# A change to a kernel

A Trainium2 kernel in raw Bass. Each change is traced through the code before it is run; then its result is given, and at the end why.

## The inputs

From the reference program:

~~~python
kernel_name = 'mk_hybrid_d1_jaxref_r8_39ab5f'
~~~

The reference program's inputs, by name, type and shape:

~~~text
L0_attn_a_content: float32 [4, 1024, 128]
L0_attn_a_Wq: float32 [128, 128]
L0_attn_a_Wk: float32 [128, 128]
L0_attn_a_Wv: float32 [128, 128]
L0_attn_b_w_qkv: float32 [384, 128]
L0_attn_b_w_out: float32 [128, 128]
L0_attn_b_b_out: float32 [128]
L0_ffn_router_w: float32 [128, 8]
L0_ffn_expert_bias: float32 [8]
L0_ffn_w1: float32 [8, 128, 128]
L0_ffn_w2: float32 [8, 128, 128]
L0_ffn_w3: float32 [8, 128, 128]
L0_ffn_sw1: float32 [128, 128]
L0_ffn_sw2: float32 [128, 128]
L0_ffn_sw3: float32 [128, 128]
~~~

## The kernel

This version passes the check below. Parts that the changes do not touch are left out, as marked.

~~~python
from contextlib import ExitStack
import numpy as np
import concourse.bass as bass
from concourse import mybir
F32 = mybir.dt.float32
BF16 = mybir.dt.bfloat16
ALU = mybir.AluOpType
ACT = mybir.ActivationFunctionType
AX = mybir.AxisListType
P = 128
B = 4
S = 1024
D = 128
HD = 8
NG = 4
GH = 4
GR = GH * HD
NT = S // P
# ... lines 19 to 24 stand in the diff
PARTS = 3
PR = 32
MAXROW = PARTS * PR
VW = (HD + 1) * GH
EPS = 1e-5
SCALE = float(HD) ** -0.5
DMA = 16
class Buffers:
    pass
def allocate(nc, ctx):
    m = Buffers()
    def sb(name, shape, dt=F32):
        return ctx.enter_context(nc.sbuf_tensor(name, shape, dt))
    m.x = sb("x", [P, TILES * D])
    m.attn = sb("attn", [P, TILES * D])
    m.ident = sb("ident", [P, P])
    m.w_q = sb("w_q", [P, 2, 2, D])
    m.w_v = sb("w_v", [P, D])
    m.w_out = sb("w_out", [P, D])
    m.b_out = sb("b_out", [P, D])
    m.rope = m.attn[:, 0:2 * S].rearrange("p (k s) -> p k s", k=2)
    m.w_router = sb("w_router", [P, E])
    m.e_bias = sb("e_bias", [P, E])
    m.w1 = sb("w1", [P, NE, D])
    m.w2 = sb("w2", [P, NE, D])
    m.w3 = sb("w3", [P, NE, D])
    m.gates = sb("gates", [P, TILES, NE])
# ... lines 52 to 60 stand in the diff
    m.room = m.probs[:, :, :, :].rearrange("p a h s -> p (a h s)")
    m.vg = sb("vg", [P, NG, NT, VW])
    m.causal = sb("causal", [P, P])
    m.w01 = sb("w01", [P, HD + 1])
    m.ps_one = ctx.enter_context(nc.psum_tensor("ps_one", [P, 2, CHUNK], F32))
    m.ps_two = ctx.enter_context(nc.psum_tensor("ps_two", [P, 2, 2 * CHUNK], F32))
    m.ps_sum = ctx.enter_context(nc.psum_tensor("ps_sum", [P, 2, CHUNK], F32))
    m.q_parts = nc.dram_tensor("q_parts", (B, PARTS, P, S), BF16, kind="Internal").ap()
    m.k_parts = nc.dram_tensor("k_parts", (B, PARTS, P, S), BF16, kind="Internal").ap()
    m.v_rows = nc.dram_tensor("v_rows", (B, NG, NT, P, GR), F32, kind="Internal").ap()
    return m
def tile_cols(tile):
    return bass.ds(tile * D, D)
def chunk_cols(chunk):
    return bass.ds(chunk * CHUNK, CHUNK)
# ... lines 76 to 107 stand in the diff
            pool.memset(m.expo[:, :], -0.5)
            pool.memset(m.vg[:, :, :, GR:VW], 1.0)
            pool.memset(m.gates[:, :, E:NE], 1.0)
            pool.wait_ge(cleared, 3)
            pool.affine_select(out=m.causal[:, :], in_=m.causal[:, :], compare_op=ALU.is_ge, fill=0.0,
                               base=0, pattern=[[1, P]], channel_multiplier=-1)
            pool.affine_select(out=m.ident[:, :], in_=m.ident[:, :], compare_op=ALU.not_equal, fill=1.0,
                               base=0, pattern=[[-1, P]], channel_multiplier=1)
# ... lines 116 to 125 stand in the diff
        return ctx.enter_context(nc.semaphore(f"{tag}_{name}"))
# ... lines 127 to 132 stand in the diff
    s.turned = sem("turned")
    s.xt_done = sem("xt_done")
# ... lines 135 to 299 stand in the diff
        def sem(name):
# ... lines 301 to 307 stand in the diff
        max_loaded = sem("max_loaded")
        t_filled = sem("t_filled")
        exp_done = sem("exp_done")
# ... lines 311 to 314 left out
        passed = sem("passed")
        passed_dve = sem("passed_dve")
# ... lines 317 to 324 left out
        block = ctx.enter_context(nc.Block())
# ... lines 326 to 346 left out
        def over_groups(eng, body):
            body(0, 0, n_groups, True)
            with eng.Fori(0, B - 1) as b:
                for g in range(1, NG):
                    body(b, g, NG, False)
                body(b + 1, 0, NG, False)
            for g in range(1, NG):
# ... lines 354 to 371 stand in the diff
                    sp.dma_start(m.qx[MAXROW + c:MAXROW + c + 1, g, :, :].rearrange("p h (t q) -> p (h t) q", q=P),
                                 mparts[:, c, :]).then_inc(max_loaded, DMA)
            def body(b, g, n_left, first):
                n = b * NG + g
# ... lines 376 to 386 stand in the diff
        def _(pool):
            def split_max(n, count, first=False):
                hold(pool, two_read, count, passed)
# ... lines 390 to 393 left out
                pool.tensor_tensor(left[:, :], turned_max[:, :], mparts[:, 0, :], ALU.subtract).then_inc(split, 1)
# ... lines 395 to 397 left out
                pool.tensor_tensor(mparts[:, 2, :], left[:, :], mparts[:, 1, :], ALU.subtract).then_inc(split, 1)
            def body(b, g, n_left, first):
                n = b * NG + g
                for jj, j in enumerate(order):
                    if masked_after:
                        pool.wait_ge(exp_done, (n * STEPS + jj * GH + GH) * 2)
                        if not (first and jj < 2):
                            pool.wait_ge(pv_done, n * STEPS + 4 * (jj - 1))
                        pool.tensor_tensor(pdiag[:, jj % 2, :, :], m.probs[:, jj % 4, :, j * P:(j + 1) * P],
                                           m.causal[:, :].unsqueeze(1).to_broadcast([P, GH, P]),
                                           ALU.mult).then_inc(masked, 1)
                    if jj == 5 and n_left >= 2:
                        done = min(STEPS - NT + 2, scores_beside(n_left)) + (0 if first else 1) + 1
                        split_max(n + 1, uses_before(n, n_left, first) + done)
# ... lines 412 to 414 left out
        def _(act):
            def copy_sums(n, half):
                act.wait_ge(pv_done, (n + 1) * STEPS - 2 * (1 - half))
                act.activation(sums[:, half * CHUNK:(half + 1) * CHUNK], m.ps_sum[:, half, :],
                               ACT.Copy).then_inc(o_copied, 1)
            def body(b, g, n_left, first):
                n = b * NG + g
                for jj in range(NT):
                    if not (first and jj < 4):
                        act.wait_ge(pv_done, n * STEPS + 4 * (jj - 3))
                    for hh in range(GH):
                        for half in range(2):
                            act.wait_ge(t_filled, (n * STEPS + jj * GH + hh) * 2 + half + 1)
                            act.activation(m.probs[:, jj % 4, hh, half * CHUNK:(half + 1) * CHUNK],
                                           m.ps_one[:, half, :], ACT.Exp, scale=SCALE).then_inc(exp_done, 1)
                        if not first and (jj, hh) in ((0, 2), (1, 0)):
                            copy_sums(n - 1, jj)
            over_groups(act, body)
            for half in range(2):
                copy_sums(n_groups - 1, half)
        @block.vector
        def _(dve):
# ... lines 437 to 461 left out
            def body(b, g, n_left, first):
                n = b * NG + g
                for k, (_, kind, v) in enumerate(uses(n_left, first)):
                    count, slot = uses_before(n, n_left, first) + k, (slot_of(g, first) + k) % 2
                    if kind == "score":
                        ahead, hh, i = score_step(v)
                        take_max((g + ahead) % 2, hh, i, slot, count)
                    elif kind == "sums":
                        finish(n - 1, *((b, g - 1) if g else (b - 1, NG - 1)), slot, count)
                    else:
                        copy_max(slot, count, n + 1)
# ... lines 473 to 480 left out
        def _(pe):
# ... lines 482 to 501 left out
            def weigh(n, g, jj, quarter, first):
# ... lines 503 to 519 left out
                for k, (kind, q0, q1) in enumerate(pieces):
                    rows = HD if kind == "diagonal" else HD + 1
                    for hh in range(GH):
                        w = m.w01[:, :] if kind == "ones" else m.vg[:, g, j, hh:hh + GH * (rows - 1) + 1:GH]
                        src = pdiag[:, jj % 2, hh, :] if kind == "diagonal" else m.probs[:, jj % 4, hh, q0:q1]
                        last = pe.matmul(m.ps_sum[32 * hh:32 * hh + rows, half, q0 - half * CHUNK:q1 - half * CHUNK],
                                         w, src, start=jj == 0 and quarter % 2 == 0 and k == 0,
                                         stop=jj == NT - 1 and k == len(pieces) - 1, skip_group_check=True)
                last.then_inc(pv_done, 1)
            def body(b, g, n_left, first):
# ... lines 530 to 540 left out
                for step in range(STEPS):
                    jj, hh = divmod(step, GH)
                    exponents(jj, hh, 0)
                    while k < len(todo) and todo[k][0] == step:
                        _, kind, v = todo[k]
                        count, slot = uses_before(n, n_left, first) + k, (slot_of(g, first) + k) % 2
                        if kind == "score":
                            ahead, sh, i = score_step(v)
                            sg = (g + ahead) % NG
                            if sh == 0 and i == 0:
                                pe.wait_ge(group_loaded[sg], DMA * LOADS * (b + (g + ahead) // NG + 1))
# ... lines 552 to 563 left out
            for v in range(STEPS + NT):
                if v % STEPS == 0:
                    pe.wait_ge(group_loaded[v // STEPS], DMA * LOADS)
# ... lines 567 to 572 left out
            for quarter in range(4):
                weigh(n_groups - 1, NG - 1, NT - 1, quarter, False)
            turn_sums(n_groups - 1, uses_in_all % 2, uses_in_all)
# ... lines 576 to 620 stand in the diff
        s = norm_semaphores(nc, ctx, f"{layer}r")
        kept = sem("kept")
        scored, taken = sem("scored"), sem("taken")
        step, exped, ranked = sem("step"), sem("exped"), sem("ranked")
        room = m.room[:, B * S:]
        def scratch(n):
            return room[:, n * TILES * E:(n + 1) * TILES * E].rearrange("p (t e) -> p t e", e=E)
        logits, prob, sel, eq, rank, hot, sel2, hot2 = (scratch(n) for n in range(8))
        small = room[:, 8 * TILES * E:8 * TILES * E + 4 * TILES].rearrange("p (k t) -> p k t", k=4)
# ... lines 630 to 673 stand in the diff
            def chain(ins):
# ... lines 675 to 681 stand in the diff
            chain(dve.tensor_reduce(small[:, 1, :], prob, AX.X, ALU.add))
            chain(dve.reciprocal(small[:, 1, :], small[:, 1, :]))
            chain(dve.tensor_tensor(prob, prob, wide(1), ALU.mult))
            bias = m.e_bias[:, :].unsqueeze(1).to_broadcast([P, TILES, E])
            chain(dve.tensor_tensor(sel, prob, bias, ALU.add))
            dve.wait_ge(ranked, E)
# ... lines 688 to 697 left out
def experts(nc, m, xt_all, layer, out):
    last_layer = out is not None
    with ExitStack() as ctx:
        def sem(name):
            return ctx.enter_context(nc.semaphore(f"{layer}e_{name}"))
        h_done = sem("h_done")
        s_done = sem("s_done")
        a_done = sem("a_done")
        y_done = sem("y_done")
        acc_done = sem("acc_done")
# ... lines 708 to 713 stand in the diff
        silu = room[:, 0:1024].rearrange("p (k n) -> p k n", k=2)
        hid = room[:, 1024:2048].rearrange("p (k n) -> p k n", k=2)
        acc = room[:, 2048:3072].rearrange("p (k n) -> p k n", k=2)
        gate = room[:, 3072:3072 + 2 * CT * NE].rearrange("p (k t e) -> p k t e", k=2, t=CT)
        block = ctx.enter_context(nc.Block())
        gates_flat = m.gates[:, :, :].rearrange("p t e -> p (t e)")
        @block.tensor
        def _(pe):
# ... lines 722 to 727 left out
            def output(b, k):
                e = k % NE
                pe.wait_ge(a_done, b * (2 * NE) + k + 1)
                if k >= 2:
                    pe.wait_ge(acc_done, (b * (2 * NE) + k - 1) * CT)
                for t in range(CT):
                    last = pe.matmul(m.ps_one[:, k % 2, t * D:(t + 1) * D], hid[:, k % 2, t * P:(t + 1) * P],
                                     m.w2[:, e, :], start=True, stop=True, skip_group_check=True)
                last.then_inc(y_done, 1)
            with pe.Fori(0, B) as b:
# ... lines 738 to 742 left out
                pe.wait_ge(acc_done, (b + 1) * (2 * NE * CT))
        @block.scalar
        def _(act):
            with act.Fori(0, B) as b:
                for k in range(2 * NE):
                    act.wait_ge(h_done, b * (2 * NE) + k + 1)
                    act.activation(silu[:, k % 2, :], m.ps_two[:, k % 2, 0:CHUNK], ACT.Silu).then_inc(s_done, 1)
        @block.vector
        def _(dve):
            def begin(b, h):
# ... lines 753 to 755 left out
                dve.tensor_copy(acc[:, h, :], m.x[:, chunk_cols(chunk)]).then_inc(begun, 1)
                dve.tensor_copy(gate[:, h, :, :].rearrange("p t e -> p (t e)"),
                                gates_flat[:, bass.ds(chunk * (CT * NE), CT * NE)]).then_inc(begun, 1)
            def gather(b, k):
# ... lines 760 to 766 left out
                for t in range(CT):
                    part = acc[:, h, t * D:(t + 1) * D]
                    dve.scalar_tensor_tensor(part, m.ps_one[:, k % 2, t * D:(t + 1) * D], gate[:, h, t, e:e + 1],
                                             part, ALU.mult, ALU.add).then_inc(acc_done, 1)
                if e == NE - 1:
# ... lines 772 to 777 stand in the diff
                        begin(b, k // NE)
                    dve.wait_ge(s_done, b * (2 * NE) + k + 1)
                    dve.tensor_tensor(hid[:, k % 2, :], silu[:, k % 2, :], m.ps_two[:, k % 2, CHUNK:2 * CHUNK],
                                      ALU.mult).then_inc(a_done, 1)
# ... lines 782 to 784 left out
        if last_layer:
            @block.sync
            def _(sp):
                sp.sem_inc(acc_free, 2)
                rows = out.rearrange("b (h t p) d -> p b h t d", p=P, t=CT)
                with sp.Fori(0, B) as b:
                    for h in range(2):
                        sp.wait_ge(acc_done, (b * (2 * NE) + (h + 1) * NE) * CT)
                        sp.dma_start(rows[:, bass.ds(b, 1), h, :, :].rearrange("p b t d -> p (b t) d"),
                                     acc[:, h, :].rearrange("p (t d) -> p t d", t=CT)).then_inc(stored[h], DMA)
                        sp.wait_ge(stored[h], DMA * (b + 1))
                        sp.sem_inc(acc_free, 1)
def build(nc, a, out):
# ... lines 798 to 814 stand in the diff
def _layout(i):
    perm = np.arange(D).reshape(NG, GH, HD).transpose(0, 2, 1).reshape(-1)
    swap = np.roll(np.arange(D).reshape(NG, GH, HD), HD // 2, axis=2).transpose(0, 2, 1).reshape(-1)
# ... lines 818 to 829 left out
def _rope_tables():
    half = HD // 2
# ... lines 832 to 834 left out
    rows = np.stack([np.concatenate([cos, cos]), np.concatenate([-sin, sin])])
    rows = np.broadcast_to(rows[:, None, :, None, :], (2, NG, 2 * half, GH, S)).reshape(2, P, S)
# ... lines 837 to 848 left out
~~~

## The check

Each version is built for the chip and then run in the instruction-level simulator with its race detector on. The run must end, and the outputs must be finite and agree with the reference within bounds. A version can fail by a data race, a semaphore race, a deadlock, NaN or inf, wrong values, a read of memory that it has not written, or a refusal by the build. The simulator fills memory that was never written with NaN and refuses most reads of bytes that still belong to an earlier tile. The race detector takes semaphore waits and drains, with what follows from them, as order. Queue order serves between TensorE's matmuls and transposes, except in the row-tile case below; on another engine it does not order a compute instruction's write after an earlier compute instruction's read, whatever the distance. It also counts as data races, when nothing orders them, two engines on one PSUM bank and 32-partition quadrant, reads included; two matmuls from different row tiles of one tiling mode into one bank and quadrant; and two Pool instructions in which different Q7 cores both read or both write the same 16 partitions, the cores being counted from each operand's start partition. A wait on an engine's compute instruction covers its earlier compute instructions. Most reads of SBUF or PSUM bytes last written under another tensor's name are refused, padding included.

## Change 1, to the kernel above

~~~diff
--- before.py
+++ after.py
@@ -19,6 +19,7 @@
 TILES = B * NT
 CHUNK = 512
 CT = CHUNK // P
+CHUNKS = B * S // CHUNK
 HALVES = S // CHUNK
 E = 8
 NE = E + 1
@@ -52,9 +53,10 @@
     m.xn = sb("xn", [P, 2, CHUNK])
     m.xt = sb("xt", [P, 2, CHUNK])
     m.stats = sb("stats", [P, 2, CT, 6])
-    m.mv = sb("mv", [P, 2, CT, 2])
-    m.rstd = sb("rstd", [P, 2, CT])
-    m.expo = sb("expo", [P, CT])
+    m.mv_chunk = sb("mv_chunk", [P, 2, CT * 2])
+    m.mv = sb("mv", [P, TILES * 2])
+    m.rstd = sb("rstd", [P, TILES])
+    m.expo = sb("expo", [P, TILES])
     m.qx = sb("qx", [P, NG, GH, S], BF16)
     m.kx = sb("kx", [P, NG, GH, S], BF16)
     m.probs = sb("probs", [P, 4, GH, S])
@@ -76,32 +78,50 @@
 def hold(eng, sem, value, passed):
     eng.wait_ge(sem, value)
     eng.sem_inc(passed, 1)
+def over_chunks(eng, body, lead=0, start=0):
+    pairs = (CHUNKS - lead - start) // 2
+    def run(t, low, high):
+        body(t, low, lambda k: low + k >= 0 and high + k < CHUNKS)
+    for t in range(-lead, start):
+        run(t, t, t)
+    with eng.Fori(0, pairs) as i:
+        for h in range(2):
+            run(i * 2 + (start + h), start + h, start + h + 2 * pairs - 2)
+    for t in range(start + 2 * pairs, CHUNKS):
+        run(t, t, t)
+def moments(dve, m, s, chunk, h):
+    hold(dve, s.stats_kept, chunk, s.passed_dve)
+    for t in range(CT):
+        dve.bn_stats(m.stats[:, h, t, :], m.x[:, tile_cols(chunk * CT + t)]).then_inc(s.moments, 1)
+    hold(dve, s.moments, chunk * CT + CT, s.passed_dve)
+    for t in range(CT):
+        dve.bn_aggr(m.mv_chunk[:, h, t * 2:t * 2 + 2], m.stats[:, h, t, :]).then_inc(s.stats_done, 1)
+    hold(dve, s.stats_done, chunk * CT + CT, s.passed_dve)
+    dve.tensor_copy(m.mv[:, bass.ds(chunk * (CT * 2), CT * 2)], m.mv_chunk[:, h, :]).then_inc(s.stats_kept, 1)
 def setup(nc, m, a):
     with ExitStack() as ctx:
+        x_loaded = [ctx.enter_context(nc.semaphore(f"x_loaded{b}")) for b in range(B)]
         loaded = ctx.enter_context(nc.semaphore("loaded"))
         cleared = ctx.enter_context(nc.semaphore("cleared"))
         zeroed = ctx.enter_context(nc.semaphore("zeroed"))
+        s = norm_semaphores(nc, ctx, "s")
         block = ctx.enter_context(nc.Block())
         loads = [
-            (m.x[:, :].rearrange("p (t d) -> p t d", d=D), a["x"].rearrange("b (t p) d -> p (b t) d", p=P)),
             (m.w_q[:, 0, 0, :], a["a_wq"]),
             (m.w_q[:, 1, 0, :], a["a_wk"]),
             (m.w_v[:, :], a["a_wv"]),
-            (m.w_out[:, :], a["b_wout"]),
-            (m.b_out[:, :], a["b_bias"].partition_broadcast(P)),
-            (m.w_router[:, :], a["router"]),
-            (m.e_bias[:, :], a["e_bias"].partition_broadcast(P)),
         ]
-        for w, routed, shared in ((m.w1, "w1", "sw1"), (m.w3, "w3", "sw3"), (m.w2, "w2", "sw2")):
-            loads.append((w[:, 0:E, :], a[routed].rearrange("e i o -> i e o")))
-            loads.append((w[:, E, :], a[shared]))
         @block.sync
         def _(sp):
+            for b in range(B):
+                sp.dma_start(m.x[:, b * NT * D:(b + 1) * NT * D].rearrange("p (t d) -> p t d", d=D),
+                             a["x"][b, :, :].rearrange("(t p) d -> p t d", p=P)).then_inc(x_loaded[b], DMA)
             for out, src in loads:
                 sp.dma_start(out, src).then_inc(loaded, DMA)
             sp.wait_ge(loaded, DMA * len(loads))
         @block.gpsimd
         def _(pool):
+            pool.memset(m.kx[:, :, :, :].bitcast(F32), 0.0).then_inc(zeroed, 1)
             pool.memset(m.ident[:, :], 0.0).then_inc(cleared, 1)
             pool.memset(m.w01[:, :], 0.0).then_inc(cleared, 1)
             pool.memset(m.causal[:, :], 1.0).then_inc(cleared, 1)
@@ -116,10 +136,12 @@
             pool.memset(m.w01[:, HD:HD + 1], 1.0)
         @block.vector
         def _(dve):
-            dve.memset(m.qx[:, :, :, :], 0.0).then_inc(zeroed, 1)
-            dve.memset(m.kx[:, :, :, :], 0.0).then_inc(zeroed, 1)
+            dve.memset(m.qx[:, :, :, :].bitcast(F32), 0.0)
             dve.memset(m.ps_sum[:, :, :], 0.0)
-            dve.wait_ge(zeroed, 2)
+            for chunk in range(CHUNKS):
+                dve.wait_ge(x_loaded[chunk // HALVES], DMA)
+                moments(dve, m, s, chunk, chunk % 2)
+            dve.wait_ge(zeroed, 1)
             dve.memset(m.kx[MAXROW:MAXROW + PARTS, :, :, :], 1.0)
 def norm_semaphores(nc, ctx, tag):
     def sem(name):
@@ -127,6 +149,7 @@
     s = Buffers()
     s.moments = sem("moments")
     s.stats_done = sem("stats_done")
+    s.stats_kept = sem("stats_kept")
     s.shifted = sem("shifted")
     s.rstd_done = sem("rstd_done")
     s.xn_done = sem("xn_done")
@@ -135,165 +158,200 @@
     s.passed_dve = sem("passed_dve")
     s.passed_pool = sem("passed_pool")
     return s
-def norm_dve_moments(nc, dve, m, s, chunk, h):
+def norm_pool_rstd(pool, m, s):
+    pool.tensor_scalar(m.rstd[:, :], m.mv[:, 1:2 * TILES:2], EPS, 0.0, ALU.add, ALU.add).then_inc(s.shifted, 1)
+    pool.wait_ge(s.shifted, 1)
+    pool.tensor_tensor(m.rstd[:, :], m.rstd[:, :], m.expo[:, :], ALU.pow).then_inc(s.rstd_done, 1)
+def norm_dve_apply(dve, m, s, chunk, low):
+    if low <= 0:
+        dve.wait_ge(s.rstd_done, 1)
+    if low >= 2:
+        dve.wait_ge(s.turned, chunk - 1)
     for t in range(CT):
-        dve.bn_stats(m.stats[:, h, t, :], m.x[:, tile_cols(chunk * CT + t)]).then_inc(s.moments, 1)
-    hold(dve, s.moments, chunk * CT + CT, s.passed_dve)
-    for t in range(CT):
-        dve.bn_aggr(m.mv[:, h, t, :], m.stats[:, h, t, :]).then_inc(s.stats_done, 1)
-def norm_pool_rstd(nc, pool, m, s, chunk, h):
-    hold(pool, s.stats_done, chunk * CT + CT, s.passed_pool)
-    pool.tensor_scalar(m.rstd[:, h, :], m.mv[:, h, :, 1], EPS, 0.0, ALU.add, ALU.add).then_inc(s.shifted, 1)
-    pool.wait_ge(s.shifted, chunk + 1)
-    pool.tensor_tensor(m.rstd[:, h, :], m.rstd[:, h, :], m.expo[:, :], ALU.pow).then_inc(s.rstd_done, 1)
-def norm_dve_apply(nc, dve, m, s, chunk, h):
-    dve.wait_ge(s.stats_done, chunk * CT + CT)
-    dve.wait_ge(s.rstd_done, chunk + 1)
-    for t in range(CT):
-        dve.tensor_scalar(m.xn[:, h, t * P:(t + 1) * P], m.x[:, tile_cols(chunk * CT + t)],
-                          m.mv[:, h, t, 0:1], m.rstd[:, h, t:t + 1],
+        tile = chunk * CT + t
+        dve.tensor_scalar(m.xn[:, low % 2, t * P:(t + 1) * P], m.x[:, tile_cols(tile)],
+                          m.mv[:, bass.ds(tile * 2, 1)], m.rstd[:, bass.ds(tile, 1)],
                           ALU.subtract, ALU.mult).then_inc(s.xn_done, 1)
-def norm_pe_turn(nc, pe, m, s, chunk, h):
+def norm_pe_turn(pe, m, s, chunk, low):
+    h = low % 2
     pe.wait_ge(s.xn_done, chunk * CT + CT)
+    if low >= 2:
+        pe.wait_ge(s.xt_done, chunk - 1)
     for t in range(CT):
         last = pe.transpose(m.ps_one[:, h, t * P:(t + 1) * P], m.xn[:, h, t * P:(t + 1) * P], m.ident[:, :])
     last.then_inc(s.turned, 1)
-def over_chunks(eng, body):
-    with eng.Fori(0, B - 1) as b:
-        for h in range(2):
-            body(b * 2 + h, h, True)
-    for h in range(2):
-        body(2 * (B - 1) + h, h, h == 0)
-def project(nc, m, layer, weights):
+LOADS = 2 * PARTS * PARTS + 1
+def load_group(sp, m, b, g, group_loaded):
+    for p in range(PARTS):
+        for c in range(PARTS):
+            r = p * PR + c * HD
+            for dst, src, part in ((m.qx, m.q_parts, p), (m.kx, m.k_parts, c)):
+                rows = src[bass.ds(b, 1), part, g * GR:(g + 1) * GR, :]
+                sp.dma_start(dst[r:r + HD, g, :, :].rearrange("p h s -> p (h s)"),
+                             rows.rearrange("b (d h) s -> (b d) (h s)", h=GH)).then_inc(group_loaded[g], DMA)
+    sp.dma_start(m.vg[:, g, :, 0:GR],
+                 m.v_rows[bass.ds(b, 1), g, :, :, :].rearrange("b t p r -> p (b t) r")
+                 ).then_inc(group_loaded[g], DMA)
+def project(nc, m, layer, weights, later, group_loaded):
     rope = layer == "b"
     with ExitStack() as ctx:
         def sem(name):
             return ctx.enter_context(nc.semaphore(f"{layer}p_{name}"))
         s = norm_semaphores(nc, ctx, f"{layer}p")
         w_loaded = sem("w_loaded")
+        later_loaded = sem("later_loaded")
         qk_done = sem("qk_done")
         v_done = sem("v_done")
         v_copied = sem("v_copied")
-        turned_q = sem("turned_q")
+        product = sem("product")
         rotated = sem("rotated")
         high = sem("high")
         rest1 = sem("rest1")
         middle = sem("middle")
-        low = sem("low")
+        low_done = sem("low_done")
         stored = [sem(f"stored{h}") for h in range(2)]
         staging_free = sem("staging_free")
         room = m.room
-        rest = room[:, 0:1024]
-        prod_c, prod_s = room[:, 1024:2048], room[:, 2048:3072]
-        full = room[:, 3072:4096]
-        vbuf = room[:, 4096:5120].rearrange("p (h n) -> p h n", h=2)
-        pbuf = room[:, 5120:8192].bitcast(BF16).rearrange("p (h c n) -> p h c n", h=2, c=PARTS)
-        qk = m.ps_two[:, 0, :]
-        qk_swapped = m.ps_two[:, 1, :]
+        prod = room[:, 0:4096].rearrange("p (h k n) -> p h k n", h=2, k=2)
+        rest = room[:, 4096:6144].rearrange("p (h n) -> p h n", h=2)
+        vbuf = room[:, 6144:7168].rearrange("p (h n) -> p h n", h=2)
+        pbuf = room[:, 7168:10240].bitcast(BF16).rearrange("p (h c n) -> p h c n", h=2, c=PARTS)
+        USES = 2 if rope else 1
+        def source(h):
+            return prod[:, h, 0, :] if rope else m.ps_two[:, h, :]
         block = ctx.enter_context(nc.Block())
         @block.sync
         def _(sp):
             for out, src in weights:
                 sp.dma_start(out, src).then_inc(w_loaded, DMA)
+            for out, src in later:
+                sp.dma_start(out, src).then_inc(later_loaded, DMA)
             sp.sem_inc(staging_free, 2)
-            def body(b, h):
+            def store(b, h):
                 chunk = b * 2 + h
-                sp.wait_ge(low, chunk + 1)
-                sp.wait_ge(middle, chunk + 1)
-                for c in range(PARTS):
-                    for i, dst in enumerate((m.q_parts, m.k_parts)):
-                        out = dst[bass.ds(b, 1), c, :, h * CHUNK:(h + 1) * CHUNK].rearrange("b p n -> (b p) n")
-                        sp.dma_start(out, pbuf[:, h, c, i * CHUNK:(i + 1) * CHUNK]).then_inc(stored[h], DMA)
                 sp.wait_ge(v_copied, chunk + 1)
                 for t in range(CT):
                     out = m.v_rows[bass.ds(b, 1), :, h * CT + t, :, :].rearrange("b g p r -> p (b g) r")
                     sp.dma_start(out, vbuf[:, h, t * D:(t + 1) * D].rearrange("p (g r) -> p g r", g=NG)
                                  ).then_inc(stored[h], DMA)
+                for c, part_done in enumerate((high, middle, low_done)):
+                    sp.wait_ge(part_done, chunk + 1)
+                    for i, dst in enumerate((m.q_parts, m.k_parts)):
+                        out = dst[bass.ds(b, 1), c, :, h * CHUNK:(h + 1) * CHUNK].rearrange("b p n -> (b p) n")
+                        sp.dma_start(out, pbuf[:, h, c, i * CHUNK:(i + 1) * CHUNK]).then_inc(stored[h], DMA)
+            def release(b, h):
                 sp.wait_ge(stored[h], (b + 1) * (DMA * (2 * PARTS + CT)))
                 sp.sem_inc(staging_free, 1)
-            with sp.Fori(0, B) as b:
-                for h in range(2):
-                    body(b, h)
+            def pair(b, first=False):
+                store(b, 0)
+                if not first:
+                    release(b - 1, 1)
+                store(b, 1)
+                release(b, 0)
+            pair(0, first=True)
+            pair(1)
+            for g in range(3):
+                load_group(sp, m, 0, g, group_loaded)
+            with sp.Fori(0, B - 2) as b:
+                pair(b + 2)
+            release(B - 1, 1)
+            if later:
+                sp.wait_ge(later_loaded, DMA * len(later))
         @block.gpsimd
         def _(pool):
-            norm_pool_rstd(nc, pool, m, s, 0, 0)
-            def body(chunk, h, more):
-                if more:
-                    norm_pool_rstd(nc, pool, m, s, chunk + 1, 1 - h)
-                if rope:
-                    pool.wait_ge(turned_q, chunk * 2 + 2)
-                    pool.tensor_tensor(full, prod_c, prod_s, ALU.add).then_inc(rotated, 1)
-            over_chunks(pool, body)
+            norm_pool_rstd(pool, m, s)
+            def body(t, low, has):
+                if rope and has(2):
+                    chunk, h = t + 2, low % 2
+                    pool.wait_ge(product, chunk * 2 + 2)
+                    pool.tensor_tensor(prod[:, h, 0, :], prod[:, h, 0, :], prod[:, h, 1, :], ALU.add
+                                       ).then_inc(rotated, 1)
+                if has(0):
+                    h = low % 2
+                    pool.wait_ge(middle, t + 1)
+                    pool.tensor_tensor(pbuf[:, h, 2, :], rest[:, h, :], pbuf[:, h, 1, :], ALU.subtract
+                                       ).then_inc(low_done, 1)
+            over_chunks(pool, body, lead=2)
         @block.vector
         def _(dve):
-            norm_dve_moments(nc, dve, m, s, 0, 0)
-            norm_dve_apply(nc, dve, m, s, 0, 0)
-            def body(chunk, h, more):
-                if more:
-                    norm_dve_moments(nc, dve, m, s, chunk + 1, 1 - h)
-                dve.wait_ge(qk_done, chunk + 1)
-                source = qk
-                if rope:
-                    for n, (ps, out) in enumerate(((qk, prod_c), (qk_swapped, prod_s))):
-                        table = m.rope[:, n, h * CHUNK:(h + 1) * CHUNK].unsqueeze(1).to_broadcast([P, 2, CHUNK])
-                        dve.tensor_tensor(out.rearrange("p (i n) -> p i n", i=2),
-                                          ps.rearrange("p (i n) -> p i n", i=2), table,
-                                          ALU.mult).then_inc(turned_q, 1)
-                    source = full
-                if more:
-                    norm_dve_apply(nc, dve, m, s, chunk + 1, 1 - h)
-                dve.wait_ge(high, chunk + 1)
-                dve.tensor_tensor(rest, source, pbuf[:, h, 0, :], ALU.subtract).then_inc(rest1, 1)
-                dve.wait_ge(middle, chunk + 1)
-                dve.wait_ge(rest1, chunk + 1)
-                dve.tensor_tensor(pbuf[:, h, 2, :], rest, pbuf[:, h, 1, :], ALU.subtract).then_inc(low, 1)
-                dve.wait_ge(low, chunk + 1)
-            over_chunks(dve, body)
+            def body(t, low, has):
+                if has(3):
+                    norm_dve_apply(dve, m, s, t + 3, low + 3)
+                if rope and has(1):
+                    chunk, h = t + 1, (low + 1) % 2
+                    if low + 1 <= 0:
+                        dve.wait_ge(w_loaded, DMA * len(weights))
+                    if low + 1 >= 2:
+                        dve.wait_ge(rest1, chunk - 1)
+                    for n in range(2):
+                        dve.wait_ge(qk_done, chunk * 2 + n + 1)
+                        half = low + 1 & 1
+                        table = m.rope[:, n, half * CHUNK:(half + 1) * CHUNK].unsqueeze(1).to_broadcast([P, 2, CHUNK])
+                        dve.tensor_tensor(prod[:, h, n, :].rearrange("p (i n) -> p i n", i=2),
+                                          m.ps_two[:, n, :].rearrange("p (i n) -> p i n", i=2), table,
+                                          ALU.mult).then_inc(product, 1)
+                if has(0):
+                    h = low % 2
+                    dve.wait_ge(high, t + 1)
+                    if low >= 2:
+                        dve.wait_ge(low_done, t - 1)
+                    dve.tensor_tensor(rest[:, h, :], source(h), pbuf[:, h, 0, :], ALU.subtract).then_inc(rest1, 1)
+            over_chunks(dve, body, lead=3, start=2)
         @block.scalar
         def _(act):
-            def body(chunk, h, more):
-                act.wait_ge(s.turned, chunk + 1)
-                act.activation(m.xt[:, h, :], m.ps_one[:, h, :], ACT.Copy).then_inc(s.xt_done, 1)
-                act.wait_ge(staging_free, chunk + 1)
-                if rope:
-                    act.wait_ge(rotated, chunk + 1)
-                else:
-                    act.wait_ge(qk_done, chunk + 1)
-                act.activation(pbuf[:, h, 0, :], full if rope else qk, ACT.Copy).then_inc(high, 1)
-                act.wait_ge(v_done, chunk + 1)
-                act.activation(vbuf[:, h, :], m.ps_sum[:, h, :], ACT.Copy).then_inc(v_copied, 1)
-                act.wait_ge(rest1, chunk + 1)
-                act.activation(pbuf[:, h, 1, :], rest, ACT.Copy).then_inc(middle, 1)
-            over_chunks(act, body)
+            def body(t, low, has):
+                if has(3):
+                    h = (low + 3) % 2
+                    act.wait_ge(s.turned, t + 4)
+                    act.activation(m.xt[:, h, :], m.ps_one[:, h, :], ACT.Copy).then_inc(s.xt_done, 1)
+                if has(1):
+                    chunk, h = t + 1, (low + 1) % 2
+                    act.wait_ge(staging_free, chunk + 1)
+                    act.wait_ge(v_done, chunk + 1)
+                    act.activation(vbuf[:, h, :], m.ps_sum[:, h, :], ACT.Copy).then_inc(v_copied, 1)
+                    if rope:
+                        act.wait_ge(rotated, chunk + 1)
+                    else:
+                        act.wait_ge(qk_done, chunk + 1)
+                    act.activation(pbuf[:, h, 0, :], source(h), ACT.Copy).then_inc(high, 1)
+                if has(0):
+                    h = low % 2
+                    act.wait_ge(rest1, t + 1)
+                    act.activation(pbuf[:, h, 1, :], rest[:, h, :], ACT.Copy).then_inc(middle, 1)
+            over_chunks(act, body, lead=3)
         @block.tensor
         def _(pe):
-            pe.wait_ge(w_loaded, DMA * len(weights)) if weights else None
-            def body(chunk, h, more, first=False):
-                norm_pe_turn(nc, pe, m, s, chunk, h)
-                pe.wait_ge(s.xt_done, chunk + 1)
-                for t in range(CT):
-                    last = pe.matmul(m.ps_sum[:, h, t * D:(t + 1) * D], m.xt[:, h, t * P:(t + 1) * P],
-                                     m.w_v[:, :], start=True, stop=True, skip_group_check=True)
-                last.then_inc(v_done, 1)
-                if not first:
-                    pe.wait_ge(turned_q if rope else rest1, chunk * 2 if rope else chunk)
-                for swapped in range(2 if rope else 1):
-                    for i in range(2):
-                        last = pe.matmul(m.ps_two[:, swapped, i * CHUNK:(i + 1) * CHUNK],
-                                         m.w_q[:, i, swapped, :], m.xt[:, h, :], start=True, stop=True)
-                last.then_inc(qk_done, 1)
-            body(0, 0, True, first=True)
-            with pe.Fori(0, B - 1) as b:
-                body(b * 2 + 1, 1, True)
-                body(b * 2 + 2, 0, True)
-            body(2 * B - 1, 1, False)
-def attend(nc, m, layer):
+            def body(t, low, has):
+                if has(1):
+                    norm_pe_turn(pe, m, s, t + 1, low + 1)
+                if has(0):
+                    h = low % 2
+                    if weights and low <= 0:
+                        pe.wait_ge(w_loaded, DMA * len(weights))
+                    pe.wait_ge(s.xt_done, t + 1)
+                    for n in range(USES):
+                        slot = n if rope else h
+                        if rope and low >= 1:
+                            pe.wait_ge(product, t * 2 + n - 1)
+                        if not rope and low >= 2:
+                            pe.wait_ge(rest1, t - 1)
+                        for i in range(2):
+                            last = pe.matmul(m.ps_two[:, slot, i * CHUNK:(i + 1) * CHUNK],
+                                             m.w_q[:, i, n, :], m.xt[:, h, :], start=True, stop=True)
+                        last.then_inc(qk_done, 1)
+                    if low >= 2:
+                        pe.wait_ge(v_copied, t - 1)
+                    for k in range(CT):
+                        last = pe.matmul(m.ps_sum[:, h, k * D:(k + 1) * D], m.xt[:, h, k * P:(k + 1) * P],
+                                         m.w_v[:, :], start=True, stop=True, skip_group_check=True)
+                    last.then_inc(v_done, 1)
+            over_chunks(pe, body, lead=1, start=2)
+def attend(nc, m, layer, group_loaded):
     masked_after = layer == "a"
     n_groups = B * NG
     order = list(range(NT - 1, -1, -1))
     STEPS = NT * GH
     QUARTER = S // 4
-    LOADS = 2 * PARTS * PARTS + 1
     USES = STEPS + 2
     AHEAD = STEPS + 1 + NT
     with ExitStack() as ctx:
@@ -301,7 +359,6 @@
             return ctx.enter_context(nc.semaphore(f"{layer}t_{name}"))
         def sb(name, shape, dt=F32):
             return ctx.enter_context(nc.sbuf_tensor(f"{layer}t_{name}", shape, dt))
-        group_loaded = [sem(f"group_loaded{g}") for g in range(NG)]
         two_filled = sem("two_filled")
         two_read = sem("two_read")
         split = sem("split")
@@ -354,18 +411,6 @@
                 body(B - 1, g, NG - g, False)
         @block.sync
         def _(sp):
-            def load(b, g):
-                for p in range(PARTS):
-                    for c in range(PARTS):
-                        r = p * PR + c * HD
-                        for dst, src, part in ((m.qx, m.q_parts, p), (m.kx, m.k_parts, c)):
-                            rows = src[bass.ds(b, 1), part, g * GR:(g + 1) * GR, :]
-                            sp.dma_start(dst[r:r + HD, g, :, :].rearrange("p h s -> p (h s)"),
-                                         rows.rearrange("b (d h) s -> (b d) (h s)", h=GH)
-                                         ).then_inc(group_loaded[g], DMA)
-                sp.dma_start(m.vg[:, g, :, 0:GR],
-                             m.v_rows[bass.ds(b, 1), g, :, :, :].rearrange("b t p r -> p (b t) r")
-                             ).then_inc(group_loaded[g], DMA)
             def maxima(n, g):
                 sp.wait_ge(split, 4 * n + 4)
                 for c in range(PARTS):
@@ -376,11 +421,9 @@
                 if n_left >= 4:
                     if not first:
                         sp.wait_ge(pv_done, STEPS * n)
-                    load(b + (g + 3) // NG, (g + 3) % NG)
+                    load_group(sp, m, b + (g + 3) // NG, (g + 3) % NG, group_loaded)
                 if n_left >= 2:
                     maxima(n + 1, (g + 1) % NG)
-            for g in range(3):
-                load(0, g)
             maxima(0, 0)
             over_groups(sp, body)
         @block.gpsimd
@@ -576,45 +619,73 @@
 def project_out(nc, m):
     with ExitStack() as ctx:
         def sem(name):
-            return ctx.enter_context(nc.semaphore(f"out_{name}"))
-        copied, turned, at_done = sem("copied"), sem("turned"), sem("at_done")
-        mixed, biased, added = sem("mixed"), sem("biased"), sem("added")
+            return ctx.enter_context(nc.semaphore(f"o_{name}"))
+        s = norm_semaphores(nc, ctx, "on")
+        copied = sem("copied")
+        turned = sem("turned")
+        at_done = sem("at_done")
+        mixed = sem("mixed")
+        biased = sem("biased")
+        added = sem("added")
+        mix = m.room[:, 0:2 * CHUNK].rearrange("p (h n) -> p h n", h=2)
         block = ctx.enter_context(nc.Block())
+        @block.scalar
+        def _(act):
+            def body(t, low, has):
+                if has(2):
+                    if low + 2 >= 2:
+                        act.wait_ge(turned, t + 1)
+                    act.activation(m.xn[:, low % 2, :], m.attn[:, chunk_cols(t + 2)], ACT.Copy).then_inc(copied, 1)
+                if has(1):
+                    h = (low + 1) % 2
+                    act.wait_ge(turned, t + 2)
+                    act.activation(m.xt[:, h, :], m.ps_one[:, h, :], ACT.Copy).then_inc(at_done, 1)
+            over_chunks(act, body, lead=2)
+        @block.tensor
+        def _(pe):
+            def body(t, low, has):
+                if has(1):
+                    h = (low + 1) % 2
+                    pe.wait_ge(copied, t + 2)
+                    for k in range(CT):
+                        last = pe.transpose(m.ps_one[:, h, k * P:(k + 1) * P], m.xn[:, h, k * P:(k + 1) * P],
+                                            m.ident[:, :])
+                    last.then_inc(turned, 1)
+                if has(0):
+                    h = low % 2
+                    pe.wait_ge(at_done, t + 1)
+                    if low >= 2:
+                        pe.wait_ge(biased, t - 1)
+                    for k in range(CT):
+                        last = pe.matmul(m.ps_two[:, h, k * D:(k + 1) * D], m.xt[:, h, k * P:(k + 1) * P],
+                                         m.w_out[:, :], start=True, stop=True, skip_group_check=True)
+                    last.then_inc(mixed, 1)
+            over_chunks(pe, body, lead=1, start=2)
+        @block.gpsimd
+        def _(pool):
+            def body(t, low, has):
+                x = m.x[:, chunk_cols(t)]
+                hold(pool, biased, t + 1, s.passed_pool)
+                pool.tensor_tensor(x, x, mix[:, low % 2, :], ALU.add).then_inc(added, 1)
+            over_chunks(pool, body)
         @block.vector
         def _(dve):
-            dve.tensor_copy(m.xn[:, 0, :], m.attn[:, chunk_cols(0)]).then_inc(copied, 1)
-            def body(chunk, h, more):
-                if more:
-                    dve.tensor_copy(m.xn[:, 1 - h, :], m.attn[:, chunk_cols(chunk + 1)]).then_inc(copied, 1)
-                dve.wait_ge(mixed, chunk + 1)
-                bias = m.b_out[:, :].unsqueeze(1).to_broadcast([P, CT, D])
-                out = m.ps_two[:, h, 0:CHUNK].rearrange("p (t d) -> p t d", t=CT)
-                mix = m.probs[:, 0, h, 0:CHUNK]
-                dve.tensor_tensor(mix.rearrange("p (t d) -> p t d", t=CT), out, bias, ALU.add).then_inc(biased, 1)
-                dve.wait_ge(biased, chunk + 1)
-                x = m.x[:, chunk_cols(chunk)]
-                dve.tensor_tensor(x, x, mix, ALU.add).then_inc(added, 1)
-            over_chunks(dve, body)
-        @block.scalar
-        def _(act):
-            def body(chunk, h, more):
-                act.wait_ge(turned, chunk + 1)
-                act.activation(m.xt[:, h, :], m.ps_one[:, h, :], ACT.Copy).then_inc(at_done, 1)
-            over_chunks(act, body)
-        @block.tensor
-        def _(pe):
-            def body(chunk, h, more):
-                pe.wait_ge(copied, chunk + 1)
-                for t in range(CT):
-                    last = pe.transpose(m.ps_one[:, h, t * P:(t + 1) * P], m.xn[:, h, t * P:(t + 1) * P], m.ident[:, :])
-                last.then_inc(turned, 1)
-                pe.wait_ge(at_done, chunk + 1)
-                for t in range(CT):
-                    last = pe.matmul(m.ps_two[:, h, t * D:(t + 1) * D], m.xt[:, h, t * P:(t + 1) * P], m.w_out[:, :],
-                                     start=True, stop=True, skip_group_check=True)
-                last.then_inc(mixed, 1)
-            over_chunks(pe, body)
+            def body(t, low, has):
+                if has(2):
+                    h = low % 2
+                    dve.wait_ge(mixed, t + 3)
+                    if low >= 0:
+                        dve.wait_ge(added, t + 1)
+                    bias = m.b_out[:, :].unsqueeze(1).to_broadcast([P, CT, D])
+                    dve.tensor_tensor(mix[:, h, :].rearrange("p (t d) -> p t d", t=CT),
+                                      m.ps_two[:, h, 0:CHUNK].rearrange("p (t d) -> p t d", t=CT),
+                                      bias, ALU.add).then_inc(biased, 1)
+                if has(0):
+                    hold(dve, added, t + 1, s.passed_dve)
+                    moments(dve, m, s, t, low % 2)
+            over_chunks(dve, body, lead=2)
 def route(nc, m, xt_all, layer):
+    with_moments = layer == "a"
     with ExitStack() as ctx:
         def sem(name):
             return ctx.enter_context(nc.semaphore(f"{layer}r_{name}"))
@@ -630,44 +701,53 @@
         block = ctx.enter_context(nc.Block())
         @block.gpsimd
         def _(pool):
+            if with_moments:
+                pool.wait_ge(s.stats_kept, CHUNKS)
+            norm_pool_rstd(pool, m, s)
             for e in range(E):
                 pool.memset(rank[:, :, e:e + 1], float(E - e)).then_inc(ranked, 1)
-            norm_pool_rstd(nc, pool, m, s, 0, 0)
-            def body(chunk, h, more):
-                if more:
-                    norm_pool_rstd(nc, pool, m, s, chunk + 1, 1 - h)
-            over_chunks(pool, body)
         @block.scalar
         def _(act):
-            def body(chunk, h, more):
-                act.wait_ge(s.turned, chunk + 1)
+            def body(t, low, has):
+                h = low % 2
+                act.wait_ge(s.turned, t + 1)
+                if low >= 2:
+                    act.wait_ge(scored, t - 1)
                 act.activation(m.xt[:, h, :], m.ps_one[:, h, :], ACT.Copy).then_inc(s.xt_done, 1)
-                act.activation(xt_all[:, chunk_cols(chunk)], m.ps_one[:, h, :], ACT.Copy).then_inc(kept, 1)
-            over_chunks(act, body)
+                act.activation(xt_all[:, chunk_cols(t)], m.ps_one[:, h, :], ACT.Copy).then_inc(kept, 1)
+            over_chunks(act, body, start=2)
             act.wait_ge(step, 2)
             act.activation(prob, prob, ACT.Exp).then_inc(exped, 1)
         @block.tensor
         def _(pe):
-            def body(chunk, h, more):
-                norm_pe_turn(nc, pe, m, s, chunk, h)
-                pe.wait_ge(s.xt_done, chunk + 1)
-                for t in range(CT):
-                    last = pe.matmul(m.ps_sum[:, h, t * E:(t + 1) * E], m.xt[:, h, t * P:(t + 1) * P],
-                                     m.w_router[:, :], start=True, stop=True, skip_group_check=True)
-                last.then_inc(scored, 1)
-            over_chunks(pe, body)
+            def body(t, low, has):
+                if has(1):
+                    if low + 1 >= 2:
+                        pe.wait_ge(kept, t)
+                    norm_pe_turn(pe, m, s, t + 1, low + 1)
+                if has(0):
+                    h = low % 2
+                    pe.wait_ge(s.xt_done, t + 1)
+                    if low >= 2:
+                        pe.wait_ge(taken, t - 1)
+                    for k in range(CT):
+                        last = pe.matmul(m.ps_sum[:, h, k * E:(k + 1) * E], m.xt[:, h, k * P:(k + 1) * P],
+                                         m.w_router[:, :], start=True, stop=True, skip_group_check=True)
+                    last.then_inc(scored, 1)
+            over_chunks(pe, body, lead=1, start=2)
         @block.vector
         def _(dve):
-            norm_dve_moments(nc, dve, m, s, 0, 0)
-            norm_dve_apply(nc, dve, m, s, 0, 0)
             flat = room[:, 0:TILES * E]
-            def body(chunk, h, more):
-                if more:
-                    norm_dve_moments(nc, dve, m, s, chunk + 1, 1 - h)
-                    norm_dve_apply(nc, dve, m, s, chunk + 1, 1 - h)
-                dve.wait_ge(scored, chunk + 1)
-                dve.tensor_copy(flat[:, bass.ds(chunk * (CT * E), CT * E)], m.ps_sum[:, h, 0:CT * E]).then_inc(taken, 1)
-            over_chunks(dve, body)
+            if with_moments:
+                over_chunks(dve, lambda t, low, has: moments(dve, m, s, t, low % 2), start=2)
+            def body(t, low, has):
+                if has(2):
+                    norm_dve_apply(dve, m, s, t + 2, low + 2)
+                if has(0):
+                    dve.wait_ge(scored, t + 1)
+                    dve.tensor_copy(flat[:, bass.ds(t * (CT * E), CT * E)], m.ps_sum[:, low % 2, 0:CT * E]
+                                    ).then_inc(taken, 1)
+            over_chunks(dve, body, lead=2)
             def wide(k):
                 return small[:, k, :].unsqueeze(2).to_broadcast([P, TILES, E])
             done = [0]
@@ -675,7 +755,7 @@
                 done[0] += 1
                 ins.then_inc(step, 1)
                 dve.wait_ge(step, done[0])
-            dve.wait_ge(taken, 2 * B)
+            dve.wait_ge(taken, CHUNKS)
             chain(dve.tensor_reduce(small[:, 0, :], logits, AX.X, ALU.max))
             chain(dve.tensor_tensor(prob, logits, wide(0), ALU.subtract))
             dve.wait_ge(exped, 1)
@@ -708,6 +788,7 @@
         begun = sem("begun")
         passed = sem("passed")
         put = sem("put")
+        s = norm_semaphores(nc, ctx, f"{layer}e")
         stored = [sem(f"stored{h}") for h in range(2)]
         acc_free = sem("acc_free")
         room = m.room[:, 2 * B * S:]
@@ -772,6 +853,8 @@
                     hold(dve, acc_done, before + CT, passed)
                     if not last_layer:
                         dve.tensor_copy(m.x[:, chunk_cols(b * 2 + h)], acc[:, h, :]).then_inc(put, 1)
+                        dve.wait_ge(put, b * 2 + h + 1)
+                        moments(dve, m, s, b * 2 + h, h)
             with dve.Fori(0, B) as b:
                 for k in range(2 * NE):
                     if k % NE == 0:
@@ -798,17 +881,25 @@
     with ExitStack() as ctx:
         m = allocate(nc, ctx)
         xt_all = m.room[:, 0:B * S]
+        group_loaded = {layer: [ctx.enter_context(nc.semaphore(f"{layer}_group_loaded{g}")) for g in range(NG)]
+                        for layer in "ab"}
+        expert_loads = [
+            (m.w_out[:, :], a["b_wout"]), (m.b_out[:, :], a["b_bias"].partition_broadcast(P)),
+            (m.w_router[:, :], a["router"]), (m.e_bias[:, :], a["e_bias"].partition_broadcast(P)),
+        ]
+        for w, routed, shared in ((m.w1, "w1", "sw1"), (m.w3, "w3", "sw3"), (m.w2, "w2", "sw2")):
+            expert_loads += [(w[:, 0:E, :], a[routed].rearrange("e i o -> i e o")), (w[:, E, :], a[shared])]
         setup(nc, m, a)
-        project(nc, m, "a", [])
-        attend(nc, m, "a")
+        project(nc, m, "a", [], expert_loads, group_loaded["a"])
+        attend(nc, m, "a", group_loaded["a"])
         route(nc, m, xt_all, "a")
         experts(nc, m, xt_all, "a", None)
         project(nc, m, "b", [
             (m.w_q[:, 0, 0, :], a["b_wq"]), (m.w_q[:, 1, 0, :], a["b_wk"]),
             (m.w_q[:, 0, 1, :], a["b_wq_swapped"]), (m.w_q[:, 1, 1, :], a["b_wk_swapped"]),
             (m.w_v[:, :], a["b_wv"]), (m.rope, a["rope"]),
-        ])
-        attend(nc, m, "b")
+        ], [], group_loaded["b"])
+        attend(nc, m, "b", group_loaded["b"])
         project_out(nc, m)
         route(nc, m, xt_all, "b")
         experts(nc, m, xt_all, "b", out)
~~~

### Trace

1. The diff, hunk by hunk.
- `CHUNKS` = 4·1024/512 = 8.
- `m.mv`, `m.rstd` and `m.expo` become whole-input tables. `mv_chunk` is new.
- `over_chunks` is rewritten with `lead` and `start`. `moments` is new, with `stats_kept`.
- `setup`: `x_loaded[b]`, a Pool memset of `kx`, bitcast memsets, and moments on Vector.
- Norm helpers: one rstd pass, and apply/turn with guards on `low`.
- `load_group` moves to module level, with `group_loaded` from `build`.
- `project`: new staging layout in `room`, double `prod` and `rest`, Pool computes the third part, and SP gets `store`/`release`/`pair`.
- `attend`: its first three loads leave.
- `project_out`, `route`, `experts`: software pipelines, and moments for the next norm.
- `build`: expert weights load during `project` a.

2. Loop helper. Does `has` stay right inside the dynamic loop?
- lead 3, start 0: pairs = (8-3)//2 = 2. Explicit t = -3..-1, loop t = 0..3 with low 0,1 and high 2,3, tail 4..7.
- lead 3, start 2: pairs = 1. Explicit -3..1, loop 2,3, tail 4..7.
- lead 1, start 2: pairs = 2. Loop 2..5, high 4,5.
- lead 2, start 0: pairs = 3. Loop 0..5, and high+2 reaches 7.
All eight chunks are covered once, and parity of `low` equals parity of t.

3. `setup`. Is x read before it lands? `dve.wait_ge(x_loaded[chunk // HALVES], DMA)` uses index 0,0,1,1,..,3,3, and each semaphore has one DMA of 16, so it has landed. In `moments`, chunk 0 waits `stats_kept` 0, four `bn_stats`, `moments` ≥ 4, four `bn_aggr`, `stats_done` ≥ 4, then the copy. Chunk 7 waits `stats_kept` 7, `moments` 32 and `stats_done` 32. `mv_chunk[h]` is rewritten only after the previous copy. The `kx` row memset waits `zeroed` 1 from Pool. `qx` is cleared on Vector alone. These accesses are ordered.

4. rstd. `mv[:, 1:64:2]` gives 32 variances, matching `rstd` and `expo` [P, 32]. The `mv` bytes are written under their own name by the copies in the earlier block. The second Pool op waits `shifted` 1, and the apply at low 0 waits `rstd_done` 1.

5. `project` a, PE and Scalar: `xt` and `ps_one`. Scalar's copy of chunk t+3 overwrites the `xt` slot of chunk t+1. It waits `turned` ≥ t+4. PE issues that turn in body t+2, after the matmuls of chunk t+1 in body t+1, and a wait on it covers the earlier ones. The Trainium skill also says matmuls complete in program order. The turn of `ps_one[h]` waits `xt_done` ≥ chunk-1, so the earlier copy has finished. Both close.

6. PSUM in layer a. `ps_two[:, h]` is two 2 KiB banks per h. PE at t = 2 waits `rest1` ≥ 1, and that `rest1` follows `high` ≥ 1, so both readers of the slot are finished. `ps_sum[:, h]` is guarded by `v_copied` ≥ t-1. No bank overlap is left open here.

7. Staging. `staging_free` begins with `sp.sem_inc(staging_free, 2)`, and each `release` adds 1. Scalar takes a slot with `act.wait_ge(staging_free, chunk + 1)`. Can SP's release order feed Scalar's order? SP, pair 0:
- `store(0, 0)`: waits `v_copied`, `high`, `middle`, `low_done` ≥ 1.
- no release, because `first` is true.
- `store(0, 1)`: waits `v_copied`, `high`, `middle`, `low_done` ≥ 2.
- `release(0, 0)`: raises `staging_free` from 2 to 3.

8. Scalar for the first trips.
- t = -3, -2: `xt` copies of chunks 0 and 1 only.
- t = -1: `xt` copy of chunk 2. `has(1)` is chunk 0: `staging_free` ≥ 1 holds, then `vbuf`, `high` = 1. No `has(0)`.
- t = 0: `xt` of chunk 3. `has(1)` is chunk 1: `staging_free` ≥ 2 holds, `v_copied` = 2, `high` = 2. `has(0)`: `rest1` ≥ 1, `middle` = 1.
- t = 1: `xt` of chunk 4. `has(1)` is chunk 2: `staging_free` ≥ 3. Only after that section comes `has(0)`, whose copy would make `middle` = 2.

9. Does anything else raise `staging_free` to 3 or `middle` to 2? Only `release` raises the first, on SP, and `release(0, 0)` stands after `store(0, 1)`. Inside that, the loop over `(high, middle, low_done)` executes `sp.wait_ge(part_done, chunk + 1)`, so it needs `middle` ≥ 2. Only Scalar's `has(0)` section raises `middle`, and for chunk 1 that is body t = 1, behind the wait for 3. Scalar holds at `staging_free` = 2 and SP holds at `middle` = 1. Each is behind the other.

10. Could `has(1)` be false at t = 1? Scalar has lead 3, start 0, so t = 1 is the second half of the first trip: low 1, high 3, `low + 1` = 2 ≥ 0 and `high + 1` = 4 < 8. It is true. Could `pair` have released earlier? The `if not first` branch releases only b-1, and is skipped. The cycle stands.

11. Do the other engines reach this point, and in order? PE body 2 needs `xt_done` ≥ 3, given in Scalar's t = -1. Vector body 0 gives `rest1` = 1 after `high` ≥ 1, and body 1 gives 2 after `high` ≥ 2. Pool gives `low_done` = 1 after `middle` ≥ 1, then waits for 2. Nothing on these queues adds to the two stalled semaphores.

12. The remaining places, briefly. In `route`, the Scalar guard `low >= 2` is used with start 2, so loop trips keep it. `project_out`'s Scalar body tests `low + 2 >= 2`, true for the loop. In `experts`, the x copy is waited through `put` before `moments`. SBUF growth is under 1 KiB per partition. Later stages lie behind the stall.

13. Weighing. Steps 7 to 10 give a circular wait between SP and Scalar in the first projection, independent of timing. It comes in the first block after `setup`, whose accesses closed. No earlier race, unwritten read or illegal operand was found. The forecast is a hang in `project` a at chunk 2's staging wait.

Verdict before the run: it deadlocks (chance of passing: 3 in 100).

### Result

The version deadlocked.

~~~text
DeadlockException: Deadlock detected!
simulate(): machine quiescent with 30 timeline(s) still parked — deadlock:
  Core 0: ACT waits for SP, SP waits for ACT.
  The program has branches, so an instruction said to be still to come may never run.
  Core 0: ACT is stuck at I-606 (EventSemaphore, just before kernel.py:311): ap_staging_free (Sem148) is 2 and must be >= 3. SP I-266 (EventSemaphore, just before kernel.py:235) would add 1, but comes 4 instructions after I-260, where SP is stuck; 5 more instructions would add to it.
  Core 0: SP is stuck at I-260 (DMACopy, kernel.py:241): ap_middle (Sem144) is 1 and must be >= 2. ACT I-598 (Activation, kernel.py:320) adds 1 on each pass of its loop, and ACT
~~~

## Trying a fix

Steps 7 to 10 found it: the message's ACT at ap_staging_free 2, needing 3, and SP at ap_middle 1, needing 2, are that cycle. Every later chunk repeats it, so Scalar must raise `middle` before taking the next staging slot; reordering SP's releases alone leaves less slack.

~~~diff
--- before.py
+++ after.py
@@ -305,4 +305,8 @@
                     act.wait_ge(s.turned, t + 4)
                     act.activation(m.xt[:, h, :], m.ps_one[:, h, :], ACT.Copy).then_inc(s.xt_done, 1)
+                if has(0):
+                    h = low % 2
+                    act.wait_ge(rest1, t + 1)
+                    act.activation(pbuf[:, h, 1, :], rest[:, h, :], ACT.Copy).then_inc(middle, 1)
                 if has(1):
                     chunk, h = t + 1, (low + 1) % 2
@@ -315,8 +319,4 @@
                         act.wait_ge(qk_done, chunk + 1)
                     act.activation(pbuf[:, h, 0, :], source(h), ACT.Copy).then_inc(high, 1)
-                if has(0):
-                    h = low % 2
-                    act.wait_ge(rest1, t + 1)
-                    act.activation(pbuf[:, h, 1, :], rest[:, h, :], ACT.Copy).then_inc(middle, 1)
             over_chunks(act, body, lead=3)
         @block.tensor
~~~

Before waiting for `staging_free` t+2, Scalar now raises `middle` to t+1, so SP can finish the store of chunk t and release chunk t-1. The earlier `rest1` wait needs only `high` of chunk t, given in body t-1. In layer b, Pool's `product` wait for chunk t+2 also needs nothing from the postponed section. No count or buffer changes. The main risk is a race or mistake in later blocks, which the hang kept from running. Chance of passing: 82 in 100.

The patched version stopped with an error in the simulator.

~~~text
RuntimeError: Attempt to update semaphore #115 br_ranked but uncleared and last updated by s_moments
~~~

### A second try, on top of the first

The first fault is gone: the run passed both projections, and one that the hang hid now shows. `br_ranked` got Sem115, last updated by setup's `s_moments` and never cleared. `ap_middle` 144 and `ap_staging_free` 148 fit numbers likely handed out in sequence from 100, freed ones unused until 255; `s_moments` is then the sixteenth. After the wrap, 100 to 107 are the live `group_loaded` and 124 down to 115 serve up to `br_ranked`, ten too many; experts b takes 21 more. So 31 allocations must go if no freed number is to be handed out again. The change set this off: a tenth norm semaphore, and full sets in `setup`, `project_out` and `experts` that use only part. Creating the two halves on demand drops 5, 5, and 5 plus 10 there, and 5 in each `project`: 35.

~~~diff
--- before.py
+++ after.py
@@ -105,5 +105,5 @@
         cleared = ctx.enter_context(nc.semaphore("cleared"))
         zeroed = ctx.enter_context(nc.semaphore("zeroed"))
-        s = norm_semaphores(nc, ctx, "s")
+        s = norm_semaphores(nc, ctx, "s", with_turn=False)
         block = ctx.enter_context(nc.Block())
         loads = [
@@ -144,18 +144,20 @@
             dve.wait_ge(zeroed, 1)
             dve.memset(m.kx[MAXROW:MAXROW + PARTS, :, :, :], 1.0)
-def norm_semaphores(nc, ctx, tag):
+def norm_semaphores(nc, ctx, tag, with_moments=True, with_turn=True):
     def sem(name):
         return ctx.enter_context(nc.semaphore(f"{tag}_{name}"))
     s = Buffers()
-    s.moments = sem("moments")
-    s.stats_done = sem("stats_done")
-    s.stats_kept = sem("stats_kept")
-    s.shifted = sem("shifted")
-    s.rstd_done = sem("rstd_done")
-    s.xn_done = sem("xn_done")
-    s.turned = sem("turned")
-    s.xt_done = sem("xt_done")
-    s.passed_dve = sem("passed_dve")
-    s.passed_pool = sem("passed_pool")
+    if with_moments:
+        s.moments = sem("moments")
+        s.stats_done = sem("stats_done")
+        s.stats_kept = sem("stats_kept")
+        s.passed_dve = sem("passed_dve")
+        s.passed_pool = sem("passed_pool")
+    if with_turn:
+        s.shifted = sem("shifted")
+        s.rstd_done = sem("rstd_done")
+        s.xn_done = sem("xn_done")
+        s.turned = sem("turned")
+        s.xt_done = sem("xt_done")
     return s
 def norm_pool_rstd(pool, m, s):
@@ -198,5 +200,5 @@
         def sem(name):
             return ctx.enter_context(nc.semaphore(f"{layer}p_{name}"))
-        s = norm_semaphores(nc, ctx, f"{layer}p")
+        s = norm_semaphores(nc, ctx, f"{layer}p", with_moments=False)
         w_loaded = sem("w_loaded")
         later_loaded = sem("later_loaded")
@@ -621,5 +623,5 @@
         def sem(name):
             return ctx.enter_context(nc.semaphore(f"o_{name}"))
-        s = norm_semaphores(nc, ctx, "on")
+        s = norm_semaphores(nc, ctx, "on", with_turn=False)
         copied = sem("copied")
         turned = sem("turned")
@@ -789,5 +791,5 @@
         passed = sem("passed")
         put = sem("put")
-        s = norm_semaphores(nc, ctx, f"{layer}e")
+        s = norm_semaphores(nc, ctx, f"{layer}e", with_moments=not last_layer, with_turn=False)
         stored = [sem(f"stored{h}") for h in range(2)]
         acc_free = sem("acc_free")
~~~

The surplus is 31 and the patch drops 35 allocations, so no freed number should be handed out again, with 4 to spare. `route` keeps its full set, so nothing unprinted there can miss a name, and every printed use elsewhere has its semaphore. No wait or increment changes. The count rests on the likely sequential allocator. What remains unseen is `route` b, `experts` b and the comparison of the outputs; layer a already ran the same forms. Chance of passing: 86 in 100.

The patched version passed the check.

The run confirms both patches together within the simulator; the patched version was not run on a chip. They cure the cycle and the number shortage, and give up only that Scalar may issue chunk t+1's `vbuf` copy and high part ahead of chunk t's middle part. That 31 was the exact surplus stays inferred. "layer a already ran the same forms" is false: only `experts` b stores `out`. "needs only `high` of chunk t" in the first try is too narrow: from t = 2 on Vector also waits for `low_done` ≥ t-1, which rests on the `middle` that Scalar raised in body t-2, so the order still holds. `project` a still allocates `product` and `rotated` unused.

## Why change 1 failed

The deciding rule is in the code: SP and Scalar each run their waits in program order, and they deadlock when each holds, behind its own wait, the increment that the other needs. Before the change, Scalar finished `middle` for a chunk before the next chunk's staging wait, and SP handled one chunk at a time.

The second fault has its own rule: a semaphore number that another name has updated may not be updated under a new name while it is uncleared. Likely the smaller sets protected the kernel before the change, because the numbers did not run out.

A chip would hang on the first fault too: the waits are unsatisfiable on every schedule, and the Trainium skill's page "Debugging Trainium Hangs" names unsatisfiable semaphore waits as a cause of hangs.

The trace in hindsight. The forecast was right and the cause is the real one. Steps 8 and 9 decided it, and step 10 ruled out the escapes: at t = 1 high is 3, so `high + 1` is 4 < 8, and `first` skips the early release. The failing run stopped in the first projection and could not settle step 12 on `route`, `project_out` and `experts`; the patched version passed with their pipelines as the change wrote them. The trace did not count semaphores, although the change enlarges the norm set and creates it in three more functions, four more times in all. That second fault showed only once the hang was gone.

To carry over. When a change both software-pipelines a producer across chunks and delays the release of its staging slots, run the first trips of both queues by hand. Check that the credit for chunk n+2 does not wait on any stage of chunk n+1 that the producer issues only after taking that credit. When a shared helper creates semaphores, also count them over the whole kernel, once for each call.
